# A change to a kernel

A Trainium2 kernel in raw Bass. Each change is traced through the code before it is run; then its result is given, and at the end why.

## The inputs

The reference program's inputs, by name, type and shape:

~~~text
x: float32 [6250, 256]
src: int32 [100000]
dst: int32 [100000]
edge_attr_64: float32 [100000, 64]
L0_gnn_Wq: float32 [256, 256]
L0_gnn_bq: float32 [256]
L0_gnn_Wk: float32 [256, 256]
L0_gnn_bk: float32 [256]
L0_gnn_Wv: float32 [256, 256]
L0_gnn_bv: float32 [256]
L0_gnn_We: float32 [256, 64]
L0_gnn_Wskip: float32 [256, 256]
L0_gnn_bskip: float32 [256]
L0_mix_Wq: float32 [256, 256]
L0_mix_bq: float32 [256]
L0_mix_Wk: float32 [256, 256]
L0_mix_bk: float32 [256]
L0_mix_Wv: float32 [256, 256]
L0_mix_bv: float32 [256]
L0_mix_Wo: float32 [256, 256]
L0_mix_bo: float32 [256]
L0_mix_W1: float32 [256, 1024]
L0_mix_b1: float32 [1024]
L0_mix_W2: float32 [1024, 256]
L0_mix_b2: float32 [256]
L0_mix_ln1_g: float32 [256]
L0_mix_ln1_b: float32 [256]
L0_mix_ln2_g: float32 [256]
L0_mix_ln2_b: float32 [256]
L0_ffn_Wr: float32 [256, 8]
L0_ffn_br: float32 [8]
L0_ffn_W1: float32 [8, 256, 256]
L0_ffn_b1: float32 [8, 256]
L0_ffn_g1: float32 [8, 256]
L0_ffn_be1: float32 [8, 256]
L0_ffn_m1: float32 [8, 256]
L0_ffn_v1: float32 [8, 256]
L0_ffn_W2: float32 [8, 256, 256]
L0_ffn_b2: float32 [8, 256]
L0_ffn_g2: float32 [8, 256]
L0_ffn_be2: float32 [8, 256]
L0_ffn_m2: float32 [8, 256]
L0_ffn_v2: float32 [8, 256]
L0_ffn_Wo: float32 [8, 256, 256]
L0_ffn_bo: float32 [8, 256]
~~~

## The kernel

This version passes the check below. Parts that the changes do not touch are left out, as marked.

~~~python
from contextlib import ExitStack
import numpy as np
import concourse.bass as bass
from concourse import mybir
F32 = mybir.dt.float32
I32 = mybir.dt.int32
F32R = mybir.dt.float32r
ALU = mybir.AluOpType
ACT = mybir.ActivationFunctionType
AX = mybir.AxisListType.X
N, E_, D, ED = 6250, 100000, 256, 64
H, C = 8, 32
T = 125
NT, ET = N // T, E_ // T
BN = 2 * T
NB = N // BN
# ... lines 17 to 19 left out
EP, E2 = ET // 2, 2 * T
SB = 18
STEPS = NB * SB
# ... lines 23 to 43 stand in the diff
R_GNN, R_MKV, R_BO, R_B2, R_G1, R_E1, R_G2, R_E2, R_BR = 0, 1024, 1536, 1792, 2048, 2304, 2560, 2816, 3072
ROWS = 3080
C_BQ, C_B1, C_G1, C_E1, C_FF = 0, 2, 10, 12, 14
COLS = C_FF + 10 * 16
def wait(eng, sem, value):
    if isinstance(value, int) and value <= 0:
        return
    eng.wait_ge(sem, value)
class Order:
    def __init__(self, eng, sem):
        self.eng, self.sem, self.n = eng, sem, 0
# ... lines 55 to 61 left out
def build(nc, a, out):
    ctx = ExitStack()
    with ctx:
        def sb(name, shape, dt=F32):
            return ctx.enter_context(nc.sbuf_tensor(name, shape, dt))
        def sem(name):
# ... lines 68 to 74 stand in the diff
        fence_d = dram("fence_d", (4, 128))
        region_x = sb("region_x", [128, NT * PV])
        early = ExitStack()
# ... lines 78 to 90 stand in the diff
        rows = region_r[0:T, ET * (RW + 2):ET * (RW + 2) + ROWS]
        cols = sb("cols", [128, COLS])
        bns = sb("bns", [128, 2, 2, 16])
        ident = sb("ident", [128, 128])
        blockm = sb("blockm", [128, 128])
# ... lines 96 to 101 stand in the diff
        walk_i = sb("walk_i", [SI, 3, SU], I32)
        walk_s = sb("walk_s", [SI, 6, SU])
        kvbd = sb("kvbd", [128, 2, KV])
        wr = sb("wr", [128, 2, NX])
# ... lines 106 to 112 stand in the diff
        wcat = weights[:, 0:2048].rearrange("p (c n) -> p c n", c=2)
        wmkv = weights[:, 2048:3072].rearrange("p (c n) -> p c n", c=2)
        wcat_p, wmkv_p = ([wx_low[:, at + 3072 * i:at + 3072 * i + size].rearrange("p (c n) -> p c n", c=2) for i in (1, 2)]
# ... lines 116 to 118 left out
        wmq = weights[:, 3072:3584].rearrange("p (c n) -> p c n", c=2)
# ... lines 120 to 123 left out
        assert 3 * 4096 <= ET * (RW + 2) + R_BR
        wxh, wxl = ([w[:, 4096 * i:4096 * (i + 1)].rearrange("p (e c n) -> p e c n", e=NX, c=2) for i in range(3)]
                    for w in (wx_up, wx_low))
        used = [0]
        def carve(start, *shape, parts=128):
            size = int(np.prod(shape))
            if start is not None:
# ... lines 131 to 137 stand in the diff
            names = "abcd"[:len(shape)]
            return flat.rearrange(f"p ({' '.join(names)}) -> p {' '.join(names)}",
# ... lines 140 to 147 stand in the diff
        xnb = carve(None, 2, D, parts=T)
        skp = carve(None, 2, D, parts=T)
        kt = carve(None, 2, D, parts=T)
        krelu = carve(None, 2, D, parts=T)
        kexp = carve(None, 2, D, parts=T)
        kphi = carve(None, 2, D, parts=T)
        vone = carve(None, 2, 2, 129, parts=T)
        zero = carve(None, 129)
        assert used[0] <= 8200
        mxt = carve(0, 2, 2, BN)
        mres = carve(None, 2, D, parts=T)
        mq, mqe, mqp = (carve(None, 2, BN) for _ in range(3))
        mat = carve(None, 2, BN)
        mx1 = carve(None, 2, D, parts=T)
# ... lines 162 to 169 stand in the diff
        mden = rec_tail[:, 6 * D:6 * D + 4 * H].rearrange("p (o t h) -> p o t h", o=2, t=2)
        assert used[0] <= 8200
        wf, wl = region_s[0:SI, 8200:8200 + EP], region_s[0:SI, 8600:8600 + EP]
        wz, wi = region_s[0:SI, 9000:9000 + EP].bitcast(I32), region_s[0:SI, 9400:9400 + EP].bitcast(I32)
        walk_k = sb("walk_k", [SI, 2 * SU], I32)
        dstb = carve(8200, RA, E2, parts=T).bitcast(I32)
        jb_all = carve(None, STEPS, parts=T)
        jneg = carve(None, STEPS, parts=T)
# ... lines 178 to 186 stand in the diff
        assert (RA + RP) * E2 + 2 * D <= 3072
        hott = tail[0:T, 3072:3072 + RA * E2].rearrange("p (r n) -> p r n", r=RA)
        scores = rec[:, :, :].rearrange("p e m -> p (e m)")[:, 0:ET * H]
        sc_a = region_x[:, 0:CE]
        sc_m = region_x[:, CE:2 * CE + 1]
        sc_f = region_s[:, 0:CE]
        CUT = 3072
# ... lines 194 to 202 stand in the diff
        fx2 = carve(None, 2, 2, D, parts=T)
        fxh, fxl = (parts_x[:, i] for i in range(2))
        fh = carve(None, 2, 2, BN)
        fh1h, fh1l, fh2h, fh2l = (parts_h[:, i] for i in range(4))
        fw = carve(None, 2, 2, NX, parts=T)
        fwt = carve(None, 2, BN, parts=NX)
        fyb = carve(None, 2, 2, D, parts=T)
        psum = ctx.enter_context(nc.psum_tensor("psum", [128, 8, 512], F32))
# ... lines 211 to 214 left out
        a_stored = [sem(f"a_stored{u}") for u in range(2)]
# ... lines 216 to 226 left out
        gather_go = sem("gather_go")
        gathered = [sem(f"gathered{r}") for r in range(RK)]
        att_in = [sem(f"att_in{r}") for r in range(RA)]
# ... lines 230 to 237 stand in the diff
        ends_ready, carry_ready, shifted, exped, back, back_out = (
            sem("ends_ready"), sem("carry_ready"), sem("shifted"), sem("exped"), sem("back"), sem("back_out"))
# ... lines 240 to 250 stand in the diff
            sem("f_wt"), sem("f_wtc"), sem("f_h1"), sem("f_r1"), sem("f_h2"), sem("f_r2"), sem("f_y"), sem("f_ya"))
        f_bo, f_bo_done, f_outr = sem("f_bo"), sem("f_bo_done"), sem("f_outr")
        f_wh, f_wl, f_xh, f_r1h, f_r2h = sem("f_wh"), sem("f_wl"), sem("f_xh"), sem("f_r1h"), sem("f_r2h")
        f_stored = [sem(f"f_stored{u}") for u in range(2)]
        CONST_A, CONST_B = 16 * 6, 16 * 9
        block = ctx.enter_context(nc.Block())
        def node_rows(t_expr, k=1):
            return bass.ds(t_expr * T, k * T)
        def tile_pair(ref, place):
            return ref[:, bass.ds(place, 2, CH), :]
# ... lines 261 to 264 left out
        def store_mix(eng, b):
            eng.wait_ge(m_outr, b + 1)
            eng.dma_start(res_d[bass.ds(b * BN, BN), :].rearrange("(t p) d -> p t d", p=T), mout[:, :, :]).then_inc(m_stored, 16)
        def twice(eng, n, body, order=()):
# ... lines 269 to 282 left out
        def _(sp):
# ... lines 284 to 289 left out
            sp.dma_start(rows[:, :], a["rows"]).then_inc(c_a, 16)
# ... lines 291 to 297 left out
            sp.dma_start(walk[0:1, 0, LAGW:LAGW + STEPS], walk_d[0:1, :]).then_inc(walk_in, 16)
            sp.dma_start(walk[0:1, 1, LAGQ:LAGQ + STEPS], walk_d[1:2, :]).then_inc(walk_in, 16)
            sp.dma_start(walk[0:1, 2, LAGP:LAGP + STEPS], walk_d[2:3, :]).then_inc(walk_in, 16)
            with nc.allow_non_contiguous_dma(reason="one row to every partition"):
                sp.dma_start(jb_all, jb_d.rearrange("i s -> (i s)").partition_broadcast(T)).then_inc(walk_in, 16)
            def store_a(t, u):
                sp.wait_ge(xnt_ready, t + 1)
                sp.wait_ge(xnb_ready, t + 1)
# ... lines 306 to 313 stand in the diff
            sp.dma_start(wmq, a["w_mq"].rearrange("(c p) n -> p c n", p=128)).then_inc(c_b, 16)
            sp.dma_start(wmo, a["w_mo"].rearrange("(c p) n -> p c n", p=128)).then_inc(c_b, 16)
            sp.dma_start(wm1, a["w_m1"].rearrange("(c p) n -> p c n", p=128)).then_inc(c_b, 16)
            sp.dma_start(wm2, a["w_m2"].rearrange("(c p) n -> p c n", p=128)).then_inc(c_b, 16)
            for half in range(2):
                sp.dma_start(we[half * ED:(half + 1) * ED, :], a["w_e"]).then_inc(c_b, 16)
            sp.dma_start(iota[:, :], a["iota"]).then_inc(c_b, 16)
# ... lines 321 to 327 stand in the diff
                sp.dma_start(mxt[:, u], xnt_d[:, :, bass.ds(b * BN, BN)].rearrange("c p n -> p c n")).then_inc(m_in[u], 16)
            def load_xn(b, u):
                wait(sp, m_x1, b - 1)
                sp.dma_start(mxn[:, u], xn_d[bass.ds(b * BN, BN), :].rearrange("(t p) d -> p t d", p=T)).then_inc(m_xn_in[u], 16)
            def load_skip(b):
                wait(sp, m_outr, b)
                sp.dma_start(mres[:, :, :], skip_d[bass.ds(b * BN, BN), :].rearrange("(t p) d -> p t d", p=T)).then_inc(m_res_in, 16)
            dst_all = a["dst"]
            sp.wait_ge(walk_in, 64)
            regs = [sp.alloc_register(f"sp_pair{s}") for s in range(SU)]
            late = [sp.alloc_register(f"sp_late{s}") for s in range(SU)]
            def load_dst(k, ra, reg):
# ... lines 340 to 345 stand in the diff
                    k, ra = b * SB + s, s % RA
# ... lines 347 to 352 stand in the diff
                        sp.dma_start(att_b[half * ED:(half + 1) * ED, ra, :], a["attr_t"][:, bass.ds(i * E2, E2)]).then_inc(att_in[ra], 16)
                    if s >= LAGW or not (isinstance(b, int) and b == 0):
                        load_dst(k - LAGW, (s - LAGW) % RA, late[s % SU])
                    if s == 5:
                        load_xn(b, u)
                    if s == 10 and not (isinstance(b, int) and b < 2):
                        load_skip(b - 2)
            with nc.allow_non_contiguous_dma(reason="one row to every partition"):
                twice(sp, NB, b_body)
# ... lines 362 to 369 stand in the diff
                    for piece, cut in zip(sc_d, (slice(0, CUT), slice(CUT - 1, CE))):
                        sp.dma_start(piece[c * H:(c + 1) * H, :],
                                     dst_flat[c:c + 1, cut].broadcast_to((H, cut.stop - cut.start))).then_inc(dst_in, 16)
                store_mix(sp, NB - 2)
                load_skip(NB - 1)
                store_mix(sp, NB - 1)
                sp.wait_ge(mask_ready, 1)
                sp.wait_ge(m_stored, 16 * NB)
# ... lines 378 to 380 left out
                sp.dma_start(fence[:, 0:4, :], fence_d.rearrange("k (c h) -> h k c", h=H)).then_inc(fence_in, 16)
                sp.wait_ge(carry_ready, 1)
                sp.dma_start(fence_d[0:2, :].rearrange("k (c h) -> h k c", h=H), fence[:, 8:10, :]).then_inc(fence_out, 16)
                sp.wait_ge(fence_out, 32)
                sp.dma_start(ends[:, 4:6], fence_d[0:2, :].rearrange("k p -> p k")).then_inc(fence_in, 16)
# ... lines 386 to 399 stand in the diff
            sp.wait_ge(acc_done, STEPS)
            def load_res(b, u):
                if not (isinstance(b, int) and b < 2):
                    sp.wait_ge(f_xn, b - 1)
                sp.dma_start(fres[:, u], res_d[bass.ds(b * BN, BN), :].rearrange("(t p) d -> p t d", p=T)).then_inc(f_in[u], 16)
            def store_out(b, u):
                sp.wait_ge(f_outr, b + 1)
                sp.dma_start(out[bass.ds(b * BN, BN), :].rearrange("(t p) d -> p t d", p=T), fyb[:, u]).then_inc(f_stored[u], 16)
# ... lines 408 to 420 left out
            sp.wait_ge(f_stored[0], 16 * ((NB + 1) // 2))
            sp.wait_ge(f_stored[1], 16 * (NB // 2))
        @block.gpsimd
        def _(pool):
            pool.dma_start(wz[:, :], a["dst_last"].broadcast_to((SI, EP))).then_inc(last_in, 16)
            nc.gpsimd.iota(wi[:, :], [[T, EP]], base=0, channel_multiplier=0).then_inc(walk_steps, 1)
            nc.gpsimd.iota(walk_k[:, 0:SU], [[T, SU]], base=0, channel_multiplier=T * SU).then_inc(walk_steps, 1)
            nc.gpsimd.iota(walk_k[:, SU:2 * SU], [[1, SU]], base=0, channel_multiplier=SU).then_inc(walk_steps, 1)
            nc.gpsimd.iota(node_i[:, :], [[0, 1]], base=0, channel_multiplier=1).then_inc(walk_steps, 1)
            pool.dma_start(src_t[:, :], a["src_t"]).then_inc(c_walk, 16)
            pool.dma_start(dst_t[:, :], a["dst_t"]).then_inc(c_walk, 16)
            pool.wait_ge(skip_row_ready, 1)
# ... lines 433 to 471 stand in the diff
            pe.wait_ge(c_a, CONST_A)
            pe.wait_ge(zero_ready, 1)
            for c in range(2):
                mm(psum[:, 6 + c, 0:129], zero[:, 0:128], zero[:, :], start=True, stop=False)
            def mm3(to, lhs, rhs, start, stop):
                mm(to, lhs[0], rhs[0], start=start, stop=False)
                mm(to, lhs[0], rhs[1], start=False, stop=False)
# ... lines 479 to 518 left out
            a_body(NT - 2, 0)
            a_body(NT - 1, 1, last_tile=True)
            state(NT - 1, 1)
            for c in range(2):
                last = mm(psum[:, 6 + c, 0:129], zero[:, 0:128], zero[:, :], start=False, stop=True)
            last.then_inc(state_done, 1)
            pe.wait_ge(c_b, CONST_B)
# ... lines 526 to 545 stand in the diff
                wait(pe, mult_done, k - 1)
                for w in range(2):
                    last = mm(psum[0:T, 2 + s % 2, w * D:(w + 1) * D], hott[:, s % RA, w * T:(w + 1) * T],
                              q_all[:, bass.ds(j, 1), :].rearrange("p o d -> p (o d)"), start=True, stop=True)
                last.then_inc(q_done, 1)
            def mix(b, u, g):
                kind = g[0]
                if kind == "q":
                    o = g[1]
                    if o == 0:
                        pe.wait_ge(m_in[u], (b // 2 + 1) * 16 if isinstance(b, int) else (b - u) * 8 + 16)
# ... lines 557 to 615 left out
            regs = [pe.alloc_register(f"pe_tile{s}") for s in range(SU)]
# ... lines 617 to 620 left out
            def b_body(b, u):
                for s in range(SB):
# ... lines 623 to 630 stand in the diff
                    if s in mix_at:
                        mix(b, u, mix_at[s])
# ... lines 633 to 638 stand in the diff
            pe.wait_ge(score_done, STEPS)
            for bt in range(CT):
                wait(pe, turned_out, bt - 3)
                tr(psum[:, bt % 4, 0:T], scores[:, bt * 128:(bt + 1) * 128], ident[0:T, 0:T]).then_inc(turned, 1)
            pe.wait_ge(exped, 1)
            for bt in range(CT):
                wait(pe, back_out, bt - 3)
# ... lines 646 to 654 stand in the diff
                for w in range(2):
                    last = mm(bank, hot[:, s % RA, w, :], pv[:, s, w, 0:PV], start=(w == 0), stop=(w == 1))
# ... lines 657 to 671 stand in the diff
                pe.wait_ge(f_xn, b + 1)
                wait(pe, f_tc, b)
                for t in range(2):
                    for c in range(2):
                        last = tr(psum[:, 6, c * BN + t * T:c * BN + (t + 1) * T], fxn[:, t, c * 128:(c + 1) * 128], ident[0:T, 0:T])
# ... lines 677 to 753 left out
            layer3(NB - 1, NX - 2)
            layer3(NB - 1, NX - 1)
        @block.scalar
        def _(act):
            copy, fn = nc.scalar.copy, nc.scalar.activation
            order = Order(act, act_o)
            def a_body(t, u):
# ... lines 761 to 767 stand in the diff
                    phi_k(t - 1, 1 - u)
            def phi_k(t, u):
# ... lines 770 to 774 left out
            for half in range(2):
                cut = slice(half * 512, (half + 1) * 512)
                copy(wcat_p[0][:, :, cut], wcat[:, :, cut]).then_inc(wa_up, 1)
            copy(wmkv_p[0], wmkv).then_inc(wa_up, 1)
# ... lines 779 to 786 left out
            copy(we_h[:, :], we[:, :]).then_inc(we_parts, 1)
            regs = [act.alloc_register(f"act_pair{s}") for s in range(SU)]
            def upper_att(k, s, turn_of):
                act.wait_ge(att_in[s % RA], turn_of * 32)
                wait(act, e_done, k - RP + 1)
                copy(att_parts[:, s % RP, :], att_b[:, s % RA, :]).then_inc(att_up, 1)
# ... lines 793 to 801 stand in the diff
                order(fn(hott[:, s % RA, :], dstb[:, s % RA, :], ACT.Abs, bias=jneg[:, bass.ds(k, 1)]))
                fn(hott[:, s % RA, :], hott[:, s % RA, :], ACT.Relu, bias=1.0, scale=-1.0).then_inc(hott_ready, 1)
            def mix(b, g):
                if g == "phi":
                    act.wait_ge(m_q, b + 1)
                    for c in range(2):
                        fn(mq[:, c, :], psum[:, 7, c * BN:(c + 1) * BN], ACT.Relu, bias=cols[:, C_BQ + c:C_BQ + c + 1])
                        last = fn(mqe[:, c, :], psum[:, 7, c * BN:(c + 1) * BN], ACT.Exp, bias=cols[:, C_BQ + c:C_BQ + c + 1])
                    last.then_inc(m_exp, 1)
                elif g == "turn":
                    act.wait_ge(m_att, b + 1)
                    copy(mat[:, :, :].rearrange("p c n -> p (c n)"), psum[:, 4, 0:2 * BN]).then_inc(m_at, 1)
# ... lines 814 to 828 left out
            def b_body(b, u):
                for s in range(SB):
                    k = b * SB + s
# ... lines 832 to 839 stand in the diff
                        mix(b, mix_at[s])
                    if s in late_at and not (isinstance(b, int) and b == 0):
# ... lines 842 to 849 stand in the diff
            for g in late_at.values():
                mix(NB - 1, g)
            order.reset()
            act.wait_ge(score_done, STEPS)
            for bt in range(CT):
                act.wait_ge(turned, bt + 1)
                copy(sc_a[:, bt * T:(bt + 1) * T], psum[:, bt % 4, 0:T]).then_inc(turned_out, 1)
            act.wait_ge(shifted, 1)
            fn(sc_a, sc_a, ACT.Exp, scale=SCALE).then_inc(exped, 1)
            sview = rec[:, :, :].rearrange("p (b c) m -> p b c m", c=CH)
            for bt in range(CT):
# ... lines 861 to 876 stand in the diff
            act.wait_ge(acc_done, STEPS)
            def turned_x(b, u):
                act.wait_ge(f_t, b + 1)
                if not (isinstance(b, int) and b < 2):
                    act.wait_ge(f_lg, b)
                    act.wait_ge(f_h1, (b - 1) * NX)
                copy(fxh[:, u].rearrange("p c n -> p (c n)"), psum[:, 6, 0:2 * BN]).then_inc(f_xh, 1)
            def upper_weights(e):
                for i in range(3):
                    copy(wxh[i][:, e].rearrange("p c n -> p (c n)"), wx[i][:, e].rearrange("p c n -> p (c n)")).then_inc(f_wh, 1)
            def relu(done, used, low, ready, bk, to, layer, b, e):
# ... lines 888 to 895 left out
                wait(act, used, n - 1)
                copy(to[:, e % 2].rearrange("p c n -> p (c n)"), fh[:, layer].rearrange("p c n -> p (c n)")).then_inc(ready, 1)
            def e_body(b, u, last_block=False):
                for e in range(NX):
# ... lines 900 to 907 left out
                    if e == 1:
                        act.wait_ge(f_wt, b + 1)
                        copy(fwt[:, u, :], psum[0:NX, 7, 256:256 + BN]).then_inc(f_wtc, 1)
# ... lines 911 to 913 left out
            copy(wr_h[:, :, :], wr[:, :, :]).then_inc(f_wh, 1)
# ... lines 915 to 928 left out
        def _(dve):
            tt, ts, stt = nc.vector.tensor_tensor, nc.vector.tensor_scalar, nc.vector.scalar_tensor_tensor
# ... lines 931 to 986 left out
            nc.vector.memset(walk.rearrange("p w n -> p (w n)"), 0).then_inc(walk_clear, 1)
            order.reset()
            def ln(t, u):
# ... lines 990 to 992 left out
                ts(xn[:, u, :], x_all[:, one, :].rearrange("p o d -> p (o d)"), st[:, 0:1], st[:, 2:3],
                   ALU.subtract, ALU.mult).then_inc(xn_ready, 1)
# ... lines 995 to 997 left out
            def phi_k(t, u):
                dve.wait_ge(kexp_ready, t + 1)
                wait(dve, state_done, t - 1)
                stt(kphi[:, u, :], kexp[:, u, :], 1.0, krelu[:, u, :], ALU.min, ALU.add).then_inc(kphi_ready, 1)
            def tables(t, u, last_tile):
# ... lines 1003 to 1009 stand in the diff
                dve.wait_ge(kv_done, t + 1)
                tt(kv[:, u, :], psum[0:T, 3, :], rows[:, R_GNN + 2 * D:R_GNN + 4 * D], ALU.add).then_inc(gnn_out, 1)
# ... lines 1012 to 1015 left out
                tt(kt[:, u, :], psum[0:T, 4 + u, 0:D], rows[:, R_MKV:R_MKV + D], ALU.add).then_inc(kt_ready, 1)
# ... lines 1017 to 1034 left out
            tt(skip_row, skip_row, rows[:, R_E2:R_E2 + D], ALU.add).then_inc(skip_row_ready, 1)
            order(tt(rows[:, R_B2:R_B2 + D], rows[:, R_B2:R_B2 + D], rows[:, R_E1:R_E1 + D], ALU.add))
            ln(0, 0)
            for half in range(2):
                dve.wait_ge(wa_up, half + 1)
                cut = slice(half * 512, (half + 1) * 512)
                tt(wcat_p[1][:, :, cut], wcat[:, :, cut], wcat_p[0][:, :, cut].bitcast(F32), ALU.subtract).then_inc(wa_low, 1)
# ... lines 1042 to 1055 left out
            dve.wait_ge(state_done, NT + 1)
# ... lines 1057 to 1063 left out
            ts(jneg, jb_all, -1.0, node[:, 0:1], ALU.mult, ALU.subtract).then_inc(jneg_ready, 1)
            order(nc.vector.memset(scores, 0.0))
            order.reset()
            regs = [dve.alloc_register(f"dve_walk{s}") for s in range(SU)]
            score_rows = scores.rearrange("p (e h) -> p e h", h=H)
            dve.wait_ge(we_parts, 1)
            tt(we_l[:, :], we[:, :], we_h[:, :].bitcast(F32), ALU.subtract).then_inc(we_parts, 1)
            def lower_att(k, s):
# ... lines 1072 to 1086 stand in the diff
                dve.wait_ge(red_done, k + 1)
                wait(dve, score_done, k)
                tt(to, to, part[:, s % 3, :].rearrange("p (w h) -> p w h", w=2), ALU.add).then_inc(score_done, 1)
            def mix(b, u, g):
                if g == "phi":
                    dve.wait_ge(m_exp, b + 1)
                    stt(mqp, mqe, 1.0, mq, ALU.min, ALU.add).then_inc(m_phi, 1)
# ... lines 1094 to 1106 left out
                elif g == "sum1":
                    dve.wait_ge(m_o, b + 1)
                    dve.wait_ge(m_xn_in[u], (b // 2 + 1) * 16 if isinstance(b, int) else (b - u) * 8 + 16)
# ... lines 1110 to 1133 left out
                elif g == "add2":
                    dve.wait_ge(m_res_in, (b + 1) * 16)
                    tt(mout[:, :, :], mx2[:, :, :], mres[:, :, :], ALU.add).then_inc(m_outr, 1)
# ... lines 1137 to 1139 left out
            def b_body(b, u):
                for s in range(SB):
                    k = b * SB + s
                    if s % SU == 0:
                        dve.load(regs, walk[0:1, 2, bass.ds(k, SU)])
                    if not (isinstance(b, int) and b == NB - 1 and s + AHEAD_LOW >= SB):
                        lower_att(k + AHEAD_LOW, s + AHEAD_LOW)
                    if s in last_at and not (isinstance(b, int) and b < 2):
                        mix(b - 2, u, last_at[s])
                    if s in late_at and not (isinstance(b, int) and b == 0):
# ... lines 1150 to 1156 stand in the diff
                        keep(k - LAGP, (s - LAGP) % SB, regs[s % SU])
            for s in range(AHEAD_LOW):
                lower_att(s, s)
            twice(dve, NB, b_body, (order,))
            total(STEPS - 1, SB - 1)
            dve.load(regs, walk[0:1, 2, STEPS:STEPS + SU])
# ... lines 1163 to 1177 left out
            dve.wait_ge(dst_in, 16 * 2 * CH)
# ... lines 1179 to 1187 left out
            order(ts(sc_m[:, 1:CE], sc_m[:, 1:CE], BIG, -BIG, ALU.mult, ALU.add))
            for g in [*late_at.values(), *last_at.values()]:
                mix(NB - 1, (NB - 1) % 2, g)
            order.reset()
            dve.wait_ge(turned_out, CT)
            dve.wait_ge(c_walk, 32)
# ... lines 1194 to 1201 stand in the diff
            order(scan(sc_f, m_fwd, sc_a, -BIG, ALU.add, ALU.max))
            order(nc.vector.tensor_copy(ends[:, 0:1], sc_f[:, CE - 1:CE]))
            order(scan(sc_f[:, ::-1], m_bwd, sc_a[:, ::-1], -BIG, ALU.add, ALU.max))
            nc.vector.tensor_copy(ends[:, 1:2], sc_f[:, 0:1]).then_inc(ends_ready, 1)
            dve.wait_ge(fence_in, 16)
            nc.vector.memset(fence[:, 4, 0:1], 0.0)
# ... lines 1208 to 1217 left out
            tt(fence[:, 9, 0:CH - 1], fence[:, 7, 1:CH], fence[:, 4, 1:CH], ALU.add).then_inc(carry_ready, 1)
# ... lines 1219 to 1222 left out
            dve.wait_ge(back, CT)
            order(nc.vector.memset(acc[:, 0:NT // 2, :], 0.0))
            order.reset()
            dve.wait_ge(acc_zero, 1)
            def add(k, s, reg):
                j = dve.snap(reg, min_val=0, max_val=NT - 1)
                dve.wait_ge(sum_done, k + 1)
                wait(dve, acc_done, k)
                to = acc[:, bass.ds(j, 1), :].rearrange("p o f -> p (o f)")
                tt(to, to, psum[0:T, 4 + s % 2, 0:PV], ALU.add).then_inc(acc_done, 1)
            def d_body(it):
                dve.load(regs, walk[0:1, 1, bass.ds(it * SU + LAGQ - LAG, SU)])
                for s in range(SU):
# ... lines 1236 to 1243 stand in the diff
                    if s >= LAG or not (isinstance(it, int) and it == 0):
                        add(k - LAG, s, regs[s])
            d_body(0)
            with dve.Fori(1, SI) as it:
                d_body(it)
            dve.load(regs, walk[0:1, 1, STEPS + LAGQ - LAG:STEPS + LAGQ - LAG + SU])
            for s in range(LAG):
                add(STEPS - LAG + s, s, regs[s])
            dve.wait_ge(acc_done, STEPS)
            def residual(b, u):
                dve.wait_ge(f_in[u], (b // 2 + 1) * 16 if isinstance(b, int) else (b - u) * 8 + 16)
# ... lines 1255 to 1277 left out
            def lower(upper_ready, ready, used, up, low, layer, b, e):
                n = b * NX + e
                dve.wait_ge(upper_ready, n + 1)
                wait(dve, used, n - 1)
# ... lines 1282 to 1285 left out
            def router(b, u):
# ... lines 1287 to 1291 left out
                tt(lg, lg, mx.broadcast_to((T, 2, NX)), ALU.subtract).then_inc(f_sm, 1)
# ... lines 1293 to 1339 left out
            def stored(b):
                dve.wait_ge(f_ya, b * NX + NX)
                dve.sem_inc(f_outr, 1)
# ... lines 1343 to 1383 left out
        "src_t": by_tile(src),
# ... lines 1385 to 1409 left out
~~~

## The check

Each version is built for the chip and then run in the instruction-level simulator with its race detector on. The run must end, and the outputs must be finite and agree with the reference within bounds. A version can fail by a data race, a semaphore race, a deadlock, NaN or inf, wrong values, a read of memory that it has not written, or a refusal by the build. The simulator fills memory that was never written with NaN and refuses most reads of bytes that still belong to an earlier tile.

## Change 1, to the kernel above

~~~diff
--- before.py
+++ after.py
@@ -23,21 +23,21 @@
 SU = 6
 SI = STEPS // SU
 assert STEPS >= EP + NT - 1 and SB % SU == 0
-RK, R, RA, RP = 9, 6, 3, 6
+RK, R, RA, RP = 6, 6, 3, 6
 CH = 16
 CE = E_ // CH
 CT = ET // CH
 RW = H + 2
 PV = D + H
 LAGD = 3
-LAGW = LAGD + 3
+LAGW = 3
 LAGQ = 5
 LAGP = 2
-AHEAD_UP = 4
-AHEAD_LOW = LAGQ + 3
+AHEAD_LOW = 3
+LAGV = 6
 LAG = 2
 KV = 128 + H // 2
-LAGS = 4
+CUT_P = 112
 WALK = STEPS + LAGQ + SU
 BIG = 1.0e30
 SCALE = float(C) ** -0.5
@@ -68,7 +68,7 @@
             return ctx.enter_context(nc.semaphore(name))
         def dram(name, shape, dt=F32):
             return nc.dram_tensor(name, shape, dt).ap()
-        k_tab, v_tab = dram("k_tab", (N, D)), dram("v_tab", (N, D))
+        kv_tab, ve_d = dram("kv_tab", (N, 2 * D)), dram("ve_d", (STEPS, T, 2, D))
         xn_d, xnt_d = dram("xn_d", (N, D)), dram("xnt_d", (2, 128, N))
         skip_d, res_d = dram("skip_d", (N, D)), dram("res_d", (N, D))
         walk_d, jb_d = dram("walk_d", (3, STEPS), I32), dram("jb_d", (SI, SU))
@@ -78,13 +78,13 @@
         with early:
             weights = early.enter_context(nc.sbuf_tensor("weights", [128, 12288], F32))
             region_r = early.enter_context(nc.sbuf_tensor("region_r", [128, ET * (RW + 2) + ROWS], F32))
-            region_s = early.enter_context(nc.sbuf_tensor("region_s", [128, 11400], F32))
+            region_s = early.enter_context(nc.sbuf_tensor("region_s", [128, 11240], F32))
         wx_low = sb("wx_low", [128, 12288], F32R)
         wx_up = sb("wx_up", [128, 12288], F32R)
         sb("rows_tail", [128, ET * (RW + 2) + ROWS - 12288])
         parts_x = sb("parts_x", [128, 2, 2, 2, BN], F32R)
         parts_h = sb("parts_h", [128, 4, 2, 2, BN], F32R)
-        sb("region_s_tail", [128, 11400 - 12 * 2 * BN])
+        sb("region_s_tail", [128, 11240 - 12 * 2 * BN])
         rec = region_r[0:T, 0:ET * RW].rearrange("p (e m) -> p e m", m=RW)
         src_t = region_r[0:T, ET * RW:ET * (RW + 1)].bitcast(I32)
         dst_t = region_r[0:T, ET * (RW + 1):ET * (RW + 2)].bitcast(I32)
@@ -96,6 +96,7 @@
         iota = sb("iota", [T, T])
         we = sb("we", [2 * ED, D])
         idx = sb("idx", [T, RK, 2], I32)
+        kv_more = sb("kv_more", [T, 2, 2, 2 * D])
         part = sb("part", [T, 3, 2 * H])
         node = sb("node", [T, 1])
         node_i = sb("node_i", [T, 1], I32)
@@ -106,7 +107,7 @@
         wr_h, wr_l = sb("wr_h", [128, 2, NX], F32R), sb("wr_l", [128, 2, NX], F32R)
         bo_e = sb("bo_e", [NX, D])
         ends = sb("ends", [128, 8])
-        fence = sb("fence", [H, 10, CH])
+        fence = weights[0:H, 12014:12014 + 10 * CH].rearrange("p (k c) -> p k c", k=10)
         stats = sb("stats", [T, 2, 16])
         ksum = sb("ksum", [128, 2])
         fsm = sb("fsm", [T, 2, 32])
@@ -131,7 +132,7 @@
                 used[0] = start
             at = used[0]
             used[0] += size
-            assert used[0] <= 11400, used
+            assert used[0] <= 11240, used
             flat = region_s[0:parts, at:at + size]
             if len(shape) == 1:
                 return flat
@@ -140,8 +141,8 @@
                                   **{n: s for n, s in zip(names[:-1], shape[:-1])})
         skip_row = rows[:, R_GNN:R_GNN + D]
         x_all = region_x[0:T, 0:NT * D].rearrange("p (t d) -> p t d", t=NT)
-        xstat = sb("xstat", [T, NT, 4])
-        xsix = sb("xsix", [T, 10, 6])
+        xstat = weights[0:T, 12014:12014 + 4 * NT].rearrange("p (t k) -> p t k", t=NT)
+        xsix = weights[0:T, 12014 + 4 * NT:12014 + 4 * NT + 60].rearrange("p (t k) -> p t k", t=10)
         xn = carve(0, 2, D, parts=T)
         xnt = carve(None, 2, 2, T)
         kv = carve(None, 2, 2 * D, parts=T)
@@ -162,8 +163,8 @@
         mx1t = carve(None, 2, BN)
         mh = carve(None, 8, BN)
         my = carve(None, 2, 2, D, parts=T)
-        mout = sb("mout", [T, 2, D])
-        mx2 = sb("mx2", [T, 2, D])
+        mout = rows[:, R_MKV:R_BO].rearrange("p (t d) -> p t d", t=2)
+        mx2 = carve(None, 2, D, parts=T)
         rec_tail = rec[:, :, :].rearrange("p e m -> p (e m)")[:, ET * H:ET * RW]
         mxn = rec_tail[:, 0:4 * D].rearrange("p (u t d) -> p u t d", u=2, t=2)
         matn = rec_tail[:, 4 * D:6 * D].rearrange("p (t d) -> p t d", t=2)
@@ -178,9 +179,9 @@
         walk = carve(None, 3, WALK, parts=1).bitcast(I32)
         q_all = x_all
         tail = weights[:, 8192:12288]
-        kg_a = tail[0:T, 0:6 * 2 * D].rearrange("p (r w d) -> p r w d", r=6, w=2)
-        kg_b = rows[:, 0:3 * 2 * D].rearrange("p (r w d) -> p r w d", r=3, w=2)
-        kg = [kg_a[:, r] for r in range(6)] + [kg_b[:, r] for r in range(3)]
+        kg_a = tail[0:T, 0:3 * 4 * D].rearrange("p (r w d) -> p r w d", r=3, w=2)
+        kg_b = rows[:, 0:4 * D].rearrange("p (w d) -> p w d", w=2)
+        kg = [kg_a[:, r] for r in range(3)] + [kg_b] + [kv_more[:, r] for r in range(2)]
         att_b = weights[:, 0:RA * E2].rearrange("p (r t) -> p r t", r=RA)
         att_parts = wx_low[:, RA * E2:(RA + RP) * E2].rearrange("p (r t) -> p r t", r=RP)
         we_h, we_l = (wx_low[:, (RA + RP) * E2 + i * D:(RA + RP) * E2 + (i + 1) * D] for i in range(2))
@@ -194,9 +195,8 @@
         sc_d = [weights[:, 0:CUT].bitcast(I32), weights[:, 8192:8192 + CE - CUT + 1].bitcast(I32)]
         acc = region_x[0:T, :].rearrange("p (t f) -> p t f", t=NT)
         vg = carve(0, R, 2, D, parts=T)
-        pv = carve(None, R, 2, D + RW, parts=T)
+        pv = carve(None, R, 2, D + H + 1, parts=T)
         hot = carve(None, RA, 2, T, parts=T)
-        att_d = carve(None, RA, E2)
         assert used[0] <= 8200
         fres = carve(12 * 2 * BN, 2, 2, D, parts=T)
         fgn = fxn = carve(None, 2, D, parts=T)
@@ -230,8 +230,8 @@
         dstb_in = [sem(f"dstb_in{r}") for r in range(RA)]
         jneg_ready, we_parts = sem("jneg_ready"), sem("we_parts")
         att_up, att_low = sem("att_up"), sem("att_low")
-        e_done, e_copied, hott_ready, q_done, mult_done, red_done, score_done = (
-            sem("e_done"), sem("e_copied"), sem("hott_ready"), sem("q_done"), sem("mult_done"), sem("red_done"), sem("score_done"))
+        e_done, idx_ready, kv_added, hott_ready, q_done, mult_done, red_done, score_done = (
+            sem("e_done"), sem("idx_ready"), sem("kv_added"), sem("hott_ready"), sem("q_done"), sem("mult_done"), sem("red_done"), sem("score_done"))
         turned, turned_out = sem("turned"), sem("turned_out")
         dst_in, mask_ready = sem("dst_in"), sem("mask_ready")
         fence_out, fence_in = sem("fence_out"), sem("fence_in")
@@ -240,11 +240,11 @@
         last_in, walk_steps, walk_ready, walk_out, walk_in = (
             sem("last_in"), sem("walk_steps"), sem("walk_ready"), sem("walk_out"), sem("walk_in"))
         rec_ready, walk_clear = sem("rec_ready"), sem("walk_clear")
-        att_zero, acc_zero = sem("att_zero"), sem("acc_zero")
+        acc_zero = sem("acc_zero")
+        ve_stored = [sem(f"ve_stored{r}") for r in range(RK)]
         meta_ready = sem("meta_ready")
         v_in = [sem(f"v_in{r}") for r in range(R)]
-        attv_in = [sem(f"attv_in{r}") for r in range(RA)]
-        ev_done, pv_ready, sum_done, acc_done = sem("ev_done"), sem("pv_ready"), sem("sum_done"), sem("acc_done")
+        hot_ready, pv_ready, sum_done, acc_done = sem("hot_ready"), sem("pv_ready"), sem("sum_done"), sem("acc_done")
         f_in = [sem(f"f_in{u}") for u in range(2)]
         f_xn, f_t, f_tc, f_lg, f_sm, f_ex, f_w = sem("f_xn"), sem("f_t"), sem("f_tc"), sem("f_lg"), sem("f_sm"), sem("f_ex"), sem("f_w")
         f_wt, f_wtc, f_h1, f_r1, f_h2, f_r2, f_y, f_ya = (
@@ -306,8 +306,7 @@
                 sp.dma_start(xn_d[node_rows(t), :], xnb[:, u, :]).then_inc(a_stored[u], 16)
                 sp.dma_start(xnt_d[:, :, node_rows(t)].rearrange("c p n -> p c n"), xnt[:, u]).then_inc(a_stored[u], 16)
                 sp.wait_ge(gnn_out, t + 1)
-                for i, tab in enumerate((k_tab, v_tab)):
-                    sp.dma_start(tab[node_rows(t), :], kv[:, u, i * D:(i + 1) * D]).then_inc(a_stored[u], 16)
+                sp.dma_start(kv_tab[node_rows(t), :], kv[:, u, :]).then_inc(a_stored[u], 16)
                 sp.dma_start(skip_d[node_rows(t), :], skp[:, u, :]).then_inc(a_stored[u], 16)
             twice(sp, NT, store_a)
             sp.wait_ge(mkv_done, NT)
@@ -321,7 +320,7 @@
             sp.dma_start(wr[:, :, :], a["w_r"].rearrange("(c p) n -> p c n", p=128)).then_inc(c_b, 16)
             sp.dma_start(bo_e[:, :], a["bo_e"]).then_inc(c_b, 16)
             for u in range(2):
-                sp.wait_ge(a_stored[u], 16 * 5 * (NT // 2))
+                sp.wait_ge(a_stored[u], 16 * 4 * (NT // 2))
             sp.wait_ge(state_ready, 1)
             def load_mix(b, u):
                 wait(sp, m_x1, b - 1)
@@ -340,6 +339,11 @@
                 i = sp.snap(reg, min_val=0, max_val=EP - 1)
                 wait(sp, hott_ready, k - RA + 1)
                 sp.dma_start(dstb[:, ra, :], dst_all[bass.ds(i * E2, E2)].partition_broadcast(T)).then_inc(dstb_in[ra], 16)
+            def store_ve(k, s):
+                sp.wait_ge(kv_added, k + 1)
+                for cut in (slice(0, CUT_P), slice(CUT_P, T)):
+                    sp.dma_start(ve_d[bass.ds(k, 1), cut].rearrange("o p w d -> p (o w) d"),
+                                 kg[s % RK][cut, :, D:2 * D]).then_inc(ve_stored[s % RK], 16)
             def b_body(b, u):
                 load_mix(b, u)
                 for s in range(SB):
@@ -347,6 +351,8 @@
                     if s % SU == 0:
                         sp.load(regs, walk[0:1, 0, bass.ds(k + LAGW, SU)])
                         sp.load(late, walk[0:1, 0, bass.ds(k, SU)])
+                    if s >= LAGV or not (isinstance(b, int) and b == 0):
+                        store_ve(k - LAGV, (s - LAGV) % SB)
                     i = sp.snap(regs[s % SU], min_val=0, max_val=EP - 1)
                     wait(sp, att_low, k - RA + 1)
                     for half in range(2):
@@ -362,8 +368,12 @@
                 sp.load(late, walk[0:1, 0, STEPS:STEPS + SU])
                 for s in range(LAGW):
                     load_dst(STEPS - LAGW + s, (STEPS - LAGW + s) % RA, late[s])
+                for s in range(LAGV):
+                    store_ve(STEPS - LAGV + s, SB - LAGV + s)
             load_skip(NB - 2)
             sp.wait_ge(score_done, STEPS)
+            for r in range(RK):
+                sp.wait_ge(ve_stored[r], 32 * (STEPS // RK))
             dst_flat = a["dst"].rearrange("(c n) -> c n", c=CH)
             with nc.allow_non_contiguous_dma(reason="replicates dst over the heads"):
                 for c in range(CH):
@@ -386,14 +396,13 @@
                 for i, name in enumerate(("w_x1", "w_x2", "w_xo")):
                     sp.dma_start(wx[i].rearrange("p e c n -> p (e c) n"),
                                  a[name].rearrange("(k p) n -> p k n", p=128)).then_inc(c_ff, 16)
-            sp.wait_ge(back_out, CT)
+            sp.wait_ge(exped, 1)
             def d_body(it):
-                sp.load(regs, walk[0:1, 0, bass.ds(it * SU + LAGW, SU)])
                 for s in range(SU):
-                    k, ra = it * SU + s, s % RA
-                    i = sp.snap(regs[s], min_val=0, max_val=EP - 1)
-                    wait(sp, ev_done, k - RA + 1)
-                    sp.dma_start(att_d[0:ED, ra, :], a["attr_t"][:, bass.ds(i * E2, E2)]).then_inc(attv_in[ra], 16)
+                    k = it * SU + s
+                    wait(sp, pv_ready, k - R + 1)
+                    for cut in (slice(0, CUT_P), slice(CUT_P, T)):
+                        sp.dma_start(vg[cut, s], ve_d[bass.ds(k, 1), cut].rearrange("o p w d -> p (o w) d")).then_inc(v_in[s], 16)
             d_body(0)
             with sp.Fori(1, SI) as it:
                 d_body(it)
@@ -433,39 +442,28 @@
             def a_body(t, u):
                 pool.wait_ge(xn_ready, t + 1)
                 if not (isinstance(t, int) and t < 2):
-                    pool.wait_ge(a_stored[u], (t - u) * 40)
+                    pool.wait_ge(a_stored[u], (t - u) * 32)
                 nc.gpsimd.tensor_tensor(xnb[:, u, :], xn[:, u, :], rows[:, R_BO:R_BO + D], ALU.add)
                 x_t = x_all[:, bass.ds(t, 1), :].rearrange("p o d -> p (o d)")
                 nc.gpsimd.tensor_tensor(x_t, x_t, skip_row, ALU.add).then_inc(xnb_ready, 1)
             twice(pool, NT, a_body)
             for u in range(2):
-                pool.wait_ge(a_stored[u], 16 * 5 * (NT // 2))
+                pool.wait_ge(a_stored[u], 16 * 4 * (NT // 2))
             def b_body(b):
                 for s in range(SB):
                     k, r = b * SB + s, s % RK
-                    pool.wait_ge(e_copied, k + 1)
+                    pool.wait_ge(idx_ready, k + 1)
+                    wait(pool, ve_stored[r], (b * (SB // RK) + s // RK) * 32)
                     pool.sem_inc(gather_go, 1)
                     for w in range(2):
                         nc.gpsimd.indirect_dma_start(
-                            kg[r][:, w, :], None, k_tab, bass.IndirectOffsetOnAxis(idx[:, r, w:w + 1], 0), compute_op=ALU.add
+                            kg[r][:, w, :], None, kv_tab, bass.IndirectOffsetOnAxis(idx[:, r, w:w + 1], 0)
                         ).then_inc(gathered[r], 16)
             b_body(0)
             with pool.Fori(1, NB) as b:
                 b_body(b)
             pool.wait_ge(back, CT)
             nc.gpsimd.memset(acc[:, NT // 2:NT, :], 0.0).then_inc(acc_zero, 1)
-            def d_body(it):
-                for s in range(SU):
-                    pool.wait_ge(meta_ready, it * SU + s + 1)
-                    pool.sem_inc(gather_go, 1)
-                    for w in range(2):
-                        nc.gpsimd.indirect_dma_start(
-                            vg[:, s, w, :], None, v_tab,
-                            bass.IndirectOffsetOnAxis(pv[:, s, w, D + H + 1:D + RW].bitcast(I32), 0), compute_op=ALU.add
-                        ).then_inc(v_in[s], 16)
-            d_body(0)
-            with pool.Fori(1, SI) as it:
-                d_body(it)
         @block.tensor
         def _(pe):
             mm, tr = nc.tensor.matmul, nc.tensor.transpose
@@ -526,20 +524,13 @@
             pe.wait_ge(state_ready, 1)
             def eproj_parts(k, s):
                 pe.wait_ge(att_low, k + 1)
-                wait(pe, e_copied, k - 1)
+                wait(pe, kv_added, k - 1)
                 for w in range(2):
                     to = psum[0:T, s % 2, w * D:(w + 1) * D]
                     att = att_parts[:, s % RP, w * T:(w + 1) * T]
                     mm(to, att, we_h[:, :], start=True, stop=False)
                     last = mm(to, att, we_l[:, :], start=False, stop=True)
                 last.then_inc(e_done, 1)
-            def eproj(k, s, turn_of):
-                pe.wait_ge(attv_in[s % RA], turn_of * 16)
-                wait(pe, meta_ready, k - 1)
-                for w in range(2):
-                    last = mm(psum[0:T, s % 2 * 2 + w, 0:D], att_d[:, s % RA, w * T:(w + 1) * T],
-                              we[:, :], start=True, stop=True)
-                last.then_inc(ev_done, 1)
             def qprod(k, s, reg):
                 j = pe.snap(reg, min_val=0, max_val=NT - 1)
                 pe.wait_ge(hott_ready, k + 1)
@@ -623,8 +614,8 @@
                     k = b * SB + s
                     if s % SU == 0:
                         pe.load(regs, walk[0:1, 1, bass.ds(k, SU)])
-                    eproj_parts(k, s)
                     if s >= LAGQ or not (isinstance(b, int) and b == 0):
+                        eproj_parts(k - LAGQ, (s - LAGQ) % SB)
                         qprod(k - LAGQ, (s - LAGQ) % SB, regs[s % SU])
                     if s in late_at and not (isinstance(b, int) and b == 0):
                         mix(b - 1, 1 - u, late_at[s])
@@ -633,6 +624,7 @@
             twice(pe, NB, b_body)
             pe.load(regs, walk[0:1, 1, STEPS:STEPS + SU])
             for s in range(LAGQ):
+                eproj_parts(STEPS - LAGQ + s, SB - LAGQ + s)
                 qprod(STEPS - LAGQ + s, SB - LAGQ + s, regs[s])
             for g in late_at.values():
                 mix(NB - 1, 0, g)
@@ -646,9 +638,8 @@
                 if bt < 4:
                     pe.wait_ge(turned_out, CT)
                 tr(psum[0:T, bt % 4, 0:128], sc_a[:, bt * T:(bt + 1) * T], ident[:, :]).then_inc(back, 1)
-            pe.wait_ge(back_out, CT)
-            pe.wait_ge(att_zero, 1)
             def sums(k, s):
+                pe.wait_ge(hot_ready, k + 1)
                 pe.wait_ge(pv_ready, k + 1)
                 bank = psum[0:T, 4 + s % 2, 0:PV]
                 wait(pe, acc_done, k - 1)
@@ -657,15 +648,10 @@
                 last.then_inc(sum_done, 1)
             def d_body(it):
                 for s in range(SU):
-                    k = it * SU + s
-                    eproj(k, s, it * (SU // RA) + s // RA + 1)
-                    if s >= LAGS or not (isinstance(it, int) and it == 0):
-                        sums(k - LAGS, (s - LAGS) % SU)
+                    sums(it * SU + s, s)
             d_body(0)
             with pe.Fori(1, SI) as it:
                 d_body(it)
-            for s in range(SU - LAGS, SU):
-                sums(STEPS - SU + s, s)
             pe.wait_ge(c_ff, 48)
             pe.wait_ge(acc_done, STEPS)
             def prelude(b, u):
@@ -761,7 +747,7 @@
                 act.wait_ge(xn_turned, t + 1)
                 wait(act, mkv_done, t - 1)
                 if not (isinstance(t, int) and t < 2):
-                    act.wait_ge(a_stored[u], (t - u) * 40)
+                    act.wait_ge(a_stored[u], (t - u) * 32)
                 copy(xnt[:, u].rearrange("p c n -> p (c n)"), psum[:, u, 0:2 * T])
                 copy(xnt_h[:, u].rearrange("p c n -> p (c n)"), psum[:, u, 0:2 * T]).then_inc(xnt_ready, 1)
                 if not (isinstance(t, int) and t == 0):
@@ -793,9 +779,7 @@
             def start_edges(k, s, reg):
                 i = act.snap(reg, min_val=0, max_val=EP - 1)
                 wait(act, red_done, k - RK + 1)
-                copy(idx[:, s % RK, :], src_t[:, bass.ds(i * 2, 2)])
-                act.wait_ge(e_done, k + 1)
-                copy(kg[s % RK], psum[0:T, s % 2, :].rearrange("p (w d) -> p w d", w=2)).then_inc(e_copied, 1)
+                copy(idx[:, s % RK, :], src_t[:, bass.ds(i * 2, 2)]).then_inc(idx_ready, 1)
             def one_hot(k, s, turn_of):
                 act.wait_ge(dstb_in[s % RA], turn_of * 16)
                 wait(act, q_done, k - RA + 1)
@@ -832,8 +816,7 @@
                     if s % SU == 0:
                         act.load(regs, walk[0:1, 0, bass.ds(k + LAGW, SU)])
                     start_edges(k, s, regs[s % SU])
-                    if not (isinstance(b, int) and b == NB - 1 and s + AHEAD_UP >= SB):
-                        upper_att(k + AHEAD_UP, s + AHEAD_UP, b * (SB // RA) + (s + AHEAD_UP) // RA + 1)
+                    upper_att(k, s, b * (SB // RA) + s // RA + 1)
                     if s >= LAGD or not (isinstance(b, int) and b == 0):
                         one_hot(k - LAGD, (s - LAGD) % SB, b * (SB // RA) + s // RA)
                     if s in mix_at:
@@ -842,8 +825,6 @@
                         mix(b - 1, late_at[s])
                     if s == 14 and not (isinstance(b, int) and b < 2):
                         store_mix(act, b - 2)
-            for s in range(AHEAD_UP):
-                upper_att(s, s, s // RA + 1)
             twice(act, NB, b_body, (order,))
             for s in range(LAGD):
                 one_hot(STEPS - LAGD + s, SB - LAGD + s, STEPS // RA)
@@ -861,16 +842,14 @@
                 act.wait_ge(back, bt + 1)
                 copy(sview[:, bt, :, 0:H], psum[0:T, bt % 4, 0:128].rearrange("p (c h) -> p c h", c=CH)).then_inc(back_out, 1)
             act.wait_ge(back_out, CT)
-            act.wait_ge(rec_ready, 2)
+            act.wait_ge(rec_ready, 1)
             def d_body(it):
                 act.load(regs, walk[0:1, 2, bass.ds(it * SU + LAGP, SU)])
                 for s in range(SU):
                     k = it * SU + s
                     place = act.snap(regs[s], min_val=0, max_val=ET - CH - 1)
                     wait(act, sum_done, k - R + 1)
-                    copy(pv[:, s, :, D:D + RW], tile_pair(rec, place))
-                    act.wait_ge(ev_done, k + 1)
-                    copy(vg[:, s, :, :], psum[0:T, s % 2 * 2:s % 2 * 2 + 2, 0:D]).then_inc(meta_ready, 1)
+                    copy(pv[:, s, :, D:D + H + 1], tile_pair(rec, place)[:, :, 0:H + 1]).then_inc(meta_ready, 1)
             d_body(0)
             with act.Fori(1, SI) as it:
                 d_body(it)
@@ -1003,7 +982,7 @@
                 dve.wait_ge(sq_done, t + 1)
                 dve.wait_ge(xnb_ready, t + 1)
                 if not (isinstance(t, int) and t < 2):
-                    dve.wait_ge(a_stored[u], (t - u) * 40)
+                    dve.wait_ge(a_stored[u], (t - u) * 32)
                 x_t = x_all[:, bass.ds(t, 1), :].rearrange("p o d -> p (o d)")
                 order(tt(skp[:, u, :], psum[0:T, 2, 0:D], x_t, ALU.add))
                 tt(x_t, psum[0:T, 2, D:2 * D], rows[:, R_GNN + D:R_GNN + 2 * D], ALU.add).then_inc(sq_read, 1)
@@ -1072,15 +1051,22 @@
                 dve.wait_ge(att_up, k + 1)
                 below = att_parts[ED:2 * ED, s % RP, :]
                 tt(below, att_b[ED:2 * ED, s % RA, :], below.bitcast(F32), ALU.subtract).then_inc(att_low, 1)
-            def multiply(k, s, turn_of):
+            def add_edges(k, s, turn_of):
                 dve.wait_ge(gathered[s % RK], turn_of * 32)
+                dve.wait_ge(e_done, k + 1)
+                rows4 = kg[s % RK].rearrange("p w (i d) -> p w i d", i=2)
+                tt(rows4, rows4, psum[0:T, s % 2, :].rearrange("p (w d) -> p w d", w=2).unsqueeze(2).broadcast_to((T, 2, 2, D)),
+                   ALU.add).then_inc(kv_added, 1)
+            def multiply(k, s):
+                dve.wait_ge(kv_added, k + 1)
                 dve.wait_ge(q_done, k + 1)
-                flat = kg[s % RK].rearrange("p w d -> p (w d)")
-                tt(flat, flat, psum[0:T, 2 + s % 2, :], ALU.mult).then_inc(mult_done, 1)
+                keys = kg[s % RK][:, :, 0:D]
+                tt(keys, keys, psum[0:T, 2 + s % 2, :].rearrange("p (w d) -> p w d", w=2), ALU.mult).then_inc(mult_done, 1)
             def total(k, s):
                 dve.wait_ge(mult_done, k + 1)
                 wait(dve, score_done, k - 2)
-                nc.vector.tensor_reduce(part[:, s % 3, :], kg[s % RK].rearrange("p w (h c) -> p (w h) c", c=C),
+                nc.vector.tensor_reduce(part[:, s % 3, :].rearrange("p (w h) -> p w h", w=2),
+                                        kg[s % RK][:, :, 0:D].rearrange("p w (h c) -> p w h c", c=C),
                                         AX, ALU.add).then_inc(red_done, 1)
             def keep(k, s, reg):
                 to = tile_pair(score_rows, dve.snap(reg, min_val=0, max_val=ET - CH - 1))
@@ -1150,7 +1136,8 @@
                         mix(b - 1, 1 - u, late_at[s])
                     if s in mix_at:
                         mix(b, u, mix_at[s])
-                    multiply(k, s, b * (SB // RK) + s // RK + 1)
+                    add_edges(k, s, b * (SB // RK) + s // RK + 1)
+                    multiply(k, s)
                     if s >= 1 or not (isinstance(b, int) and b == 0):
                         total(k - 1, (s - 1) % SB)
                     if s >= LAGP or not (isinstance(b, int) and b == 0):
@@ -1194,8 +1181,6 @@
             dve.wait_ge(turned, CT)
             by_place = rec[:, :, :].rearrange("p (b c) m -> p c b m", c=CH)
             nc.vector.tensor_copy(by_place[:, :, :, H], dst_t[:, :].rearrange("p (c b) -> p c b", c=CH)).then_inc(rec_ready, 1)
-            nc.vector.tensor_copy(by_place[:, :, :, H + 1].bitcast(I32), src_t[:, :].rearrange("p (c b) -> p c b", c=CH)).then_inc(rec_ready, 1)
-            nc.vector.memset(att_d[ED:2 * ED].rearrange("p r t -> p (r t)"), 0.0).then_inc(att_zero, 1)
             dve.wait_ge(m_stored, 16 * NB)
             scan = nc.vector.tensor_tensor_scan
             m_fwd, m_bwd = sc_m[:, 0:CE], sc_m[:, 1:CE + 1][:, ::-1]
@@ -1236,8 +1221,8 @@
                     k = it * SU + s
                     dve.wait_ge(meta_ready, k + 1)
                     wait(dve, sum_done, k - RA + 1)
-                    for w in range(2):
-                        ts(hot[:, s % RA, w, :], iota[:, :], jb_all[:, bass.ds(k, 1)], pv[:, s, w, D + H:D + H + 1], ALU.add, ALU.is_equal)
+                    stt(hot[:, s % RA], iota[:, :].unsqueeze(1).broadcast_to((T, 2, T)), jb_all[:, bass.ds(k, 1)],
+                        pv[:, s, :, D + H:D + H + 1].broadcast_to((T, 2, T)), ALU.add, ALU.is_equal).then_inc(hot_ready, 1)
                     dve.wait_ge(v_in[s], it * 32 + 32)
                     tt(pv[:, s, :, 0:D].rearrange("p w (h c) -> p w h c", h=H), vg[:, s].rearrange("p w (h c) -> p w h c", h=H),
                        pv[:, s, :, D:PV].unsqueeze(3).broadcast_to((T, 2, H, C)), ALU.mult).then_inc(pv_ready, 1)
~~~

### Trace

1. The hunks, in order.
 - Constants: RK 9→6, LAGW 6→3, AHEAD_LOW 8→3, LAGV=6, CUT_P=112. AHEAD_UP and LAGS are gone.
 - DRAM: `kv_tab` (N,512) and `ve_d` (450,T,2,256) replace the two tables.
 - SBUF: `region_s` is 11240 wide and `kv_more` is added. `fence`, `xstat` and `xsix` move into `weights` from 12014, `mout` into `rows`, `mx2` into `region_s`. `kg` has six slots of 2×512, `pv` is narrower, `att_d` is gone.
 - Semaphores: `idx_ready`, `kv_added`, `ve_stored[6]` and `hot_ready` arrive. `e_copied`, `ev_done`, `attv_in` and `att_zero` go.
 - Phase A makes four stores per tile. Phase B gathers K and V, DVE adds the edge term, and SP stores V. Phase D reloads V from `ve_d`, does no projection, and builds `hot` with one `stt`.

2. Space. Large tensors: region_x 52800 + weights 49152 + region_r 50720 + region_s 44960 = 197632 bytes. The printed small ones: cols 696, bns 256, ident and blockm 1024, iota 500, we 1024, idx 48, kv_more 8192, part 192, nodes 8, walk_i and walk_s 216, kvbd 1056, wr and its parts 192, bo_e 1024, ends 32, stats 128, ksum 8, fsm 256, walk_k 48, together 14900. The total is 212532, and rounding up to 32 bytes adds about 170. The Trainium skill's SBUF page leaves about 208 KiB (212992) after the descriptor scratch. It fits narrowly; a left-out allocation cannot be excluded.

3. Carves. STEPS = 25·18 = 450. From 8200: dstb 750, jb_all 450, jneg 450, walk 3·461 = 1383, ending at 11233 ≤ 11240. Mix: 1000+512+1500+500+512+500+2000+1024+512 = 8060 ≤ 8200. Phase D: 3072 + 6·2·265 = 6252, +750 = 7002. All bounded.

4. Aliases in `weights`. kg_a takes tail 0..3072 and hott 3072..3822, so hott ends at 12014. xstat (200) plus xsix (60) ends at 12274, and fence (160) at 12174. The parts of wcat and wmkv end at 9216. sc_d's second piece ends at 8192+3179 = 11371, below fence. kg_b takes rows 0..1024 and mout 1024..1536, which are disjoint. SP issues the wx load only after `sp.wait_ge(fence_out, 32)`, and `carry_ready` comes from DVE's last printed fence operation. Lines 1219-1222 are left out.

5. Phase A counts. Four stores give 64 per tile. Buffer u receives (t-u)/2 of them before t: (t-u)·32, as ACT, DVE and Pool now wait. At the end 16·4·25 = 1600 matches SP and Pool.

6. The gather. Is idx written first? `copy(idx...).then_inc(idx_ready, 1)` and `pool.wait_ge(idx_ready, k + 1)` order it. Is the slot free? idx_ready for k follows red_done k-5, so total(k-6) has finished reading keys. The V half is guarded by `wait(pool, ve_stored[r], (b * 3 + s // 6) * 32)` in numbers: k=5 waits for nothing, k=6 for 32, k=449 for 74·32. Each store makes two DMAs of 16, so 32 means both are whole. The next increment on that semaphore needs a gather that lies behind this wait, so the count is not ambiguous. The gather is a plain overwrite of [T,512], so no old slot content matters.

7. DVE chain. `add_edges` waits for gathered at turn·32 and for e_done. Its bank s%2 is freed for PE by `kv_added` k-1, which covers edge k-2. `multiply` waits for kv_added, and total for mult_done, so same-engine reads after writes carry semaphores. SP reads columns 256..511 of each half while multiply writes 0..255: disjoint bytes. The add has three free dimensions, like the phase-D multiply, and one PSUM input.

8. att buffers. SP reloads att_b after att_low k-2, when edge k-3 was read. ACT rewrites att_parts after e_done k-5, covering k-6 with RP=6. Turns b·6+s//3+1 times 32 fit two halves. DVE's first three lower_att calls need `upper_att` of ACT steps 0..2, and these calls need only loads.

9. Does the tighter ring deadlock? Take DVE at the top of step k'.
 - lower_att(k'+3) needs ACT step k'+3. Its start_edges waits for red_done k'-2, meaning total(k'-3), done in step k'-2. Its e_done k'-2 comes from PE step k'+2, whose kv_added and mult_done needs are k'-4.
 - one_hot(k'-1), before it on ACT, needs q_done k'-3, from PE step k'+1.
 - SP step k'+3 needs kv_added k'-2 and att_low k'+1, both done.
 - add_edges(k') needs PE step k'+5, with att_low k'+1 done at k'-3, and multiply needs hott from ACT step k'+3.
 - The gather of k' needs store k'-6, at SP step k'.
 ACT may reach step k'+4 before total(k'-1) runs, enough for PE mixes up to k'+4 if they use ACT work of the same step or earlier. The mix tables are left out, so this rests on their lags.

10. Tails. late reads walk[0] at 450..455; load_dst uses 450..452, holding the pairs of steps 447..449. load_dst(449) needs hott_ready 447, hence q_done 444, which uses gathers already allowed. Six final store_ve calls cover 444..449, and the last gather needed store 443 from SP step 449. The final wait 32·75 = 2400 equals all stores, so `ve_d` is complete before sc_d overwrites kg_a and before any reload.

11. Phase D reload. Could vg overwrite live sc_f? SP waits for `exped`, which follows `shifted`, after the printed scans; the shifting lines themselves are left out. Mix users ended at m_stored 16·NB. vg[s] is rewritten after pv_ready k-5, the multiply of k-6. v_in gains 32 per turn, matching it·32+32. The two partition cuts 0..111 and 112..124 cover T, and both layouts are w, d.

12. `hot`: stt computes (iota + jb) == dst per w, the old meaning. pv column 264 comes from `copy(... 0:H + 1)`, the rec column H behind `rec_ready` 1. hot is reused after sum_done k-2. The pv copy waits for sum_done k-5.

13. Removed PE waits on back_out and att_zero: sums now touches only banks 4 and 5, behind hot_ready and pv_ready. Those imply meta_ready, which sits after ACT's back_out wait. DVE at step k needs sum_done k-2, and PE sums(k-3) needs acc_done k-4, which add(k-5) meets. No cycle results. Accumulation pairs start with start=True.

14. Values: V now carries the split projection (we_h plus we_l, attribute upper and lower) already used for K, so the error should stay small. Semaphore total is unchanged: 15 removed or kept against 15.

15. No fault follows from the printed lines. The riskiest new access is the gather over a kg slot whose V half SP is still storing; Pool's `ve_stored[r]` wait closes it. Remaining doubt lies in the narrow SBUF margin, the unseen mix lags and the left-out users of weights above 12014. The forecast is a pass.

Verdict before the run: it passes the check (chance of passing: 77 in 100).

### Result

The version passed the check. It also gave the right result on a Trainium2 chip.

## Why change 1 passed

A near version failed with a data race:

~~~text
RaceCondition: Single-core race (core 0)
WRITE(weights) without proper synchronization with prior op READ(weights) that updates ve_stored0 to 2384, but this WRITE only waited on ve_stored0 >= 2368. Both are SDMA packets (numbered per (queue, engine) ring, over the whole run, in the order their producers registered them): prior is packets on HWDGE queue of SP (qSPDynamicHW) engines 0,1,2,3,4,5,6,7,8,9,10,11,12,13,14,15 (#2537 on engine 0); current is packets on HWDGE queue of SP (qSPDynamicHW) engines 0,1,2,3,4,5,6,7 (#2551 on engine 0): the two DMAs spray these bytes over their engines differently (or the simulator does not know whic [cut]
[cut]
~~~

From that version to this one:

~~~diff
--- before.py
+++ after.py
@@ -373,4 +373,6 @@
             load_skip(NB - 2)
             sp.wait_ge(score_done, STEPS)
+            for r in range(RK):
+                sp.wait_ge(ve_stored[r], 32 * (STEPS // RK))
             dst_flat = a["dst"].rearrange("(c n) -> c n", c=CH)
             with nc.allow_non_contiguous_dma(reason="replicates dst over the heads"):
@@ -395,6 +397,4 @@
                     sp.dma_start(wx[i].rearrange("p e c n -> p (e c) n"),
                                  a[name].rearrange("(k p) n -> p k n", p=128)).then_inc(c_ff, 16)
-            for r in range(RK):
-                sp.wait_ge(ve_stored[r], 32 * (STEPS // RK))
             sp.wait_ge(exped, 1)
             def d_body(it):
~~~

The riskiest place is the end of phase B. `store_ve` reads the V halves of `kg` by DMA, and slots 0 to 2 are `kg_a`, in `weights` from column 8192. SP then issues the `dst_flat` loads, whose second piece, `sc_d[1]`, overwrites `weights` columns 8192 to 11370. `score_done` covers the key work on those slots but not the stores. The last trip on slot 0 is edge 444, whose gather waited only for 74·32 = 2368. Its store then adds two 16s, reaching 2384 and 2400.

The passing version puts `sp.wait_ge(ve_stored[r], 32 * (STEPS // RK))`, 2400 for each slot, before those loads. The near version had it after the `wx` loads. Its message names a read of `weights` that updates `ve_stored0` to 2384 against a write knowing only 2368: likely the first cut of edge 444's store against a second-piece load. The write's engines 0 to 7 fit the H = 8 rows of such a load.

Both DMAs are issued by SP, but that does not order these two: the message puts them on engines 0 to 15 and 0 to 7 and says that they spray these bytes over their engines differently, and the Trainium skill's page on DMA bandwidth and descriptors tells authors to wait for the full completion count. The same wait also completes `ve_d` before phase D reloads it.

The trace in hindsight. The forecast was right. Step 10 decided it: it computed 32·75 = 2400 and placed that wait before `sc_d` overwrites `kg_a`, exactly what the near version lacks. Step 15 ranked the Pool wait as the riskiest instead; that wait reaches only 2368 for slot 0 and cannot cover the last store. The pass settles the space margin of step 2 and, for the simulated run, the mix lags of step 9. Steps 4, 9 and 11 leaned on left-out lines: the later users of `fence`, the mix tables, and the lines that raise `shifted`. The right result on the chip is one observation and does not by itself prove every ordering.

To carry over. When a change adds DMA stores out of a ring buffer whose bytes another phase reuses, check that the first later write to them waits for the last store's full completion count. The ring's own reuse wait stops one turn short, and the shared SP queue gives no order when the two DMAs spray the bytes over their engines differently.
